# A change to a kernel

A Trainium2 kernel in raw Bass. Each change is traced through the code before it is run; then its result is given, and at the end why.

## The inputs

From the reference program:

~~~python
kernel_name = 'mk_decoder_postln_d1_seqx_r2_33f22c'
~~~

The reference program's inputs, by name, type and shape:

~~~text
x: float32 [8, 100, 512]
ctx_1024: float32 [8, 722, 512]
L0_attn_key: float32 [1024, 4, 512]
L0_attn_value: float32 [1024, 4, 512]
L0_attn_u_w: float32 [1024, 512]
L0_attn_u_b: float32 [1024]
L0_attn_v_w: float32 [1024, 512]
L0_attn_v_b: float32 [1024]
L0_attn_o_w: float32 [512, 1024]
L0_attn_o_b: float32 [512]
L0_attn_pos: float32 [8, 1023]
L0_attn_zero: float32 [8, 1]
L0_attn_neg: float32 [8, 1023]
L0_xattn_Wq: float32 [512, 512]
L0_xattn_bq: float32 [512]
L0_xattn_Wk: float32 [512, 512]
L0_xattn_bk: float32 [512]
L0_xattn_Wv: float32 [512, 512]
L0_xattn_bv: float32 [512]
L0_xattn_Wo: float32 [512, 512]
L0_xattn_bo: float32 [512]
L0_ffn_W1: float32 [8, 2048, 512]
L0_ffn_W2: float32 [8, 512, 2048]
L0_ffn_Wr: float32 [8, 512]
~~~

## The kernel

This version passes the check below. Parts that the changes do not touch are left out, as marked.

~~~python
from collections import namedtuple
import numpy as np
import concourse.bass as bass
from concourse import mybir
F32 = mybir.dt.float32
F32R = mybir.dt.float32r
I32 = mybir.dt.int32
ALU = mybir.AluOpType
ACT = mybir.ActivationFunctionType
AX = mybir.AxisListType.X
P = 128
N, L, D = 8, 100, 512
T = N * L
HT = T // 2
KD = D // P
TILES = -(-T // P)
# ... lines 17 to 24 left out
E, DFF = 8, 2048
CAPS = (240, 240, 240, 240, 240, 184, 152, 128)
CMAX = CAPS[0]
CT = -(-CMAX // P)
CE = CAPS[1]
LATE = (2, 5, 3, 7, 4, 6)
FINAL = len(LATE) - 1
CF = CAPS[LATE[FINAL]]
MAX_OVER = 7
POS1 = MAX_OVER + 1
# ... lines 35 to 40 stand in the diff
HF = CF // 2
AHEAD = 3
NPICK = 9
RING = 4
# ... lines 45 to 47 left out
WO_FROM = 3
WARM = 5
WARM_LAST = 5
WARM_RANK = 9
# ... lines 52 to 60 stand in the diff
FIRST = 12
ORDER = [(1, 0), (1, 1), (2, 0), (1, 2), (2, 1), (1, 3), (2, 2), (2, 3)]
PER = len(ORDER)
EXTRA = 2
FIRST_LOOP = FIRST + PER - 1
TURN = [(1, 0), (2, 3), (1, 1), (2, 0), (1, 2), (2, 1), (1, 3), (2, 2)]
LATE_PIECES = len(LATE) * PER + 1
assert FIRST % RING == 0 and PER % RING == 0
Late = namedtuple("Late", "n")
def rows(t):
    return min(P, T - t * P)
# ... lines 72 to 78 stand in the diff
            offset = top[0]
            top[0] += -(-int(np.prod(shape[1:])) * 4 // 32) * 32
        return nc.alloc_sbuf_tensor_at(name, list(shape), dt, offset=offset)
    FEAT = KD * T * 4
# ... lines 83 to 109 left out
    moe_top = [region_a]
    def sb_moe(name, shape, dt=F32):
        o = moe_top[0]
        moe_top[0] += int(np.prod(shape[1:])) * 4
        assert moe_top[0] <= region_c
        return sb(name, shape, dt, o)
# ... lines 116 to 123 stand in the diff
    final_lo = sb("final_lo", [P, 2, D], F32R, region_a)
    pick_buf = [sb_moe(f"pick{i}", [P, D]) for i in range(4)]
    x2_hi = sb("x2_hi", [P, TILES, D], F32R, region_a + FEAT)
    x2_lo = sb("x2_lo", [P, TILES, D], F32R, region_a + FEAT + TILES * D * 4)
    slot0 = sb("slot0", [P, TILES, CMAX], F32R, region_a + FEAT + 2 * TILES * D * 4)
    assert region_a + FEAT + (2 * D + CMAX) * TILES * 4 <= region_c
# ... lines 130 to 136 left out
    ident = sb("ident", [P, P])
# ... lines 138 to 140 left out
    before = sb("before", [P, P])
# ... lines 142 to 144 left out
    zeros = sb("zeros", [P, D])
# ... lines 146 to 173 left out
    slots = sb("slots", [P, CMAX])
    n_over_blocks = sb("n_over_blocks", [P, 1], I32)
    row1 = sb("row1", [P, TILES], I32)
    row2 = sb("row2", [P, TILES], I32)
    gate1 = sb("gate1", [P, TILES])
    gate2 = sb("gate2", [P, TILES])
    gate_f = sb("gate_f", [P, TILES])
# ... lines 181 to 186 stand in the diff
        o = router_top[0]
        router_top[0] += -(-int(np.prod(shape[1:])) * 4 // 32) * 32
        assert router_top[0] <= region_c + 2 * FEAT
        return sb(name, shape, dt, o)
    S3 = [P, TILES, E]
    logits = sb_router("logits", S3)
    lg_exp = sb_router("lg_exp", S3)
# ... lines 194 to 217 left out
    n_over = sb_router("n_over", [P, E])
    over_sum = sb_router("over_sum", [P, E, E])
    over_end = sb_router("over_end", [P, E])
    jump = sb_router("jump", [P, E])
    past = sb_router("past", [P, POS1, E])
    of_over = sb_router("of_over", [P, POS1])
    at1 = sb_router("at1", [P, TILES])
# ... lines 225 to 230 stand in the diff
    holders = sb("holders", [P, TILES, CF], F32, holders_at)
    bank = nc.alloc_psum_tensor("bank", [P, 8, 512], F32)
    def sem(name):
        return nc.alloc_semaphore(name)
# ... lines 235 to 269 left out
    g1_mm, cross_out, h_sum = early_late("g1_mm"), early_late("cross_out"), early_late("h_sum")
    h_act, h_split_hi, h_split = early_late("h_act"), early_late("h_split_hi"), early_late("h_split")
    g2_mm, y_read, y_out = early_late("g2_mm"), early_late("y_read"), early_late("y_out")
    filled, loop_turned, early_out = sem("filled"), sem("loop_turned"), sem("early_out")
# ... lines 274 to 280 stand in the diff
    out_ready = sem("out_ready")
    out_ready_pool = sem("out_ready_pool")
    dve_step = sem("dve_step")
    V_ORDER = [0, 4, 5, 6, 1, 2, 3]
    X_PARTS = [(slice(0, 2), slice(0, HT)), (slice(2, KD), slice(0, HT)), (slice(0, KD), slice(HT, T))]
# ... lines 286 to 300 left out
    def after(g):
        return Late(g.n + 1) if isinstance(g, Late) else g + 1
    def cap(g):
        return CAPS[LATE[g.n]] if isinstance(g, Late) else CE
    def parts(c):
        n = -(-c // P)
        return [(s, s * c // n, c // n) for s in range(n)]
    def signal(pair, g, shift=0):
        return pair[1] if isinstance(g, Late) and g.n >= shift else pair[0]
# ... lines 310 to 314 left out
    def piece_slot(g, j):
        return (FIRST + ORDER.index(TURN[j])) % RING if is_first(g) else (FIRST_LOOP + j) % RING
# ... lines 317 to 323 left out
    def piece_loaded(g, j):
        slot = piece_slot(g, j)
# ... lines 326 to 337 left out
    def rows_out(n):
        return 16 * sum(len(parts(CAPS[LATE[m - 1]] if m else CE)) for m in range(n + 1))
# ... lines 340 to 342 left out
    with nc.Block() as block:
        @block.sync
        def _(sp):
            def load_piece(i):
                if i >= RING:
                    sp.wait_ge(w_lo, i - RING + 1)
                src = pieces[i] if i < FIRST else ffn_pieces[i - FIRST]
                sp.dma_start(raw[i % RING][:], src).then_inc(w_in[i % RING], 16)
            def load_x(c):
                ks, cols = X_PARTS[c]
                sp.dma_start(x_f[:, ks, cols], x_feat[:, ks, cols]).then_inc(xt_in[c], 16)
            load_x(0)
            sp.dma_start(raw[0][:, 0:1024], pieces[V0][:, 0:1024]).then_inc(v0_in, 16)
            load_x(1)
            sp.dma_start(raw[0][:, 1024:2048], pieces[V0][:, 1024:2048]).then_inc(w_in[0], 16)
            load_x(2)
            sp.dma_start(x[:, 0:FULL, :], x_tok[0:FULL * P].rearrange("(t p) d -> p t d", p=P)).then_inc(x_in, 16)
            sp.dma_start(x[0:LAST, FULL, :], x_tok[FULL * P:T]).then_inc(x_in, 16)
            load_piece(U0)
            sp.dma_start(v_bias[:], v_b.partition_broadcast(P)).then_inc(small_in, 16)
            sp.dma_start(ub_col[:], u_b).then_inc(small_in, 16)
            sp.dma_start(taps[:], mix_taps).then_inc(small_in, 16)
            sp.dma_start(bq_col[:], bq).then_inc(small_in, 16)
            sp.dma_start(bk_col[:], bk).then_inc(small_in, 16)
            sp.dma_start(wr[:], router_w).then_inc(small_in, 16)
            load_piece(U1)
            load_piece(V1)
            sp.dma_start(o_bias[:], o_b.partition_broadcast(P)).then_inc(o_bias_in, 16)
            load_piece(O0)
            sp.wait_ge(zero_set, 1)
            for r0 in range(0, ROWS, P):
                sp.dma_start(routed[r0:r0 + P], zeros[:]).then_inc(zeroed, 16)
# ... lines 375 to 377 left out
            sp.wait_ge(v_biased, 2 * TILES)
            sp.dma_start(att_bias[:], bv_bo.partition_broadcast(P)).then_inc(bias2_in, 16)
            for i in range(CTX1, FIRST):
                load_piece(i)
            def load_first(q):
                i = FIRST + q
                sp.wait_ge(w_lo, i - RING + 1)
                sp.dma_start(raw[i % RING][:], ffn_pieces[q]).then_inc(w_in[i % RING], 16)
            def source(j, mine, behind):
                which, q = TURN[j]
                expert = behind if (which, q) == (2, 3) else mine
                at = ORDER.index((which, q))
                if expert is None:
                    return ffn_pieces[at]
                return ffn_pieces[bass.ds(expert * PER + at, 1)].rearrange("a p n -> (a p) n")
            def load_ahead(g, j, from_):
                slot = piece_slot(g, j)
                sp.wait_ge(*piece_count(w_lo, w_lo_late, g, j - RING, blocks))
                sp.dma_start(raw[slot][:], from_).then_inc((w_in_late if isinstance(g, Late) else w_in)[slot], 16)
            def expert_at(pos):
                at = of_block[0:1, pos:pos + 1] if isinstance(pos, int) else of_block[0:1, bass.ds(pos, 1)]
# ... lines 399 to 405 stand in the diff
                load_first(q)
            sp.wait_ge(blocks_ready, 1)
            blocks = sp.value_load(n_over_blocks[0:1, 0:1], min_val=0, max_val=MAX_OVER) + 2
# ... lines 409 to 411 left out
            with sp.Fori(1, blocks) as g:
# ... lines 413 to 428 left out
            for t in range(TILES):
                if t in ON_POOL:
                    sp.wait_ge(out_ready_pool, ON_POOL.index(t) + 1)
                else:
                    sp.wait_ge(out_ready, t + 1 - sum(u < t for u in ON_POOL))
                sp.dma_start(out[t * P:t * P + rows(t)], x[0:rows(t), t, :]).then_inc(out_done, 16)
            sp.wait_ge(out_done, 16 * TILES)
        @block.gpsimd
        def _(pool):
            pool.memset(ident[:], 0.0).then_inc(consts, 1)
# ... lines 439 to 461 left out
            pool.memset(zeros[:], 0.0).then_inc(zero_set, 1)
# ... lines 463 to 465 left out
            for s in range(E):
                pool.memset(sizes[:, 0, :, s:s + 1], float(CAPS[s])).then_inc(consts, 1)
                pool.memset(sizes[:, 1, :, s:s + 1], float(OFF[s])).then_inc(consts, 1)
            pool.wait_ge(o_bias_in, 16)
            pool.tensor_scalar(o_bias[:], o_bias[:], 0.5, None, ALU.mult).then_inc(half_bias, 1)
# ... lines 471 to 473 left out
            for t in range(TILES):
                a = x[0:rows(t), t, :]
                pool.tensor_tensor(a, a, o_bias[0:rows(t)], ALU.add).then_inc(res1, 1)
            pool.wait_ge(bias2_in, 16)
            pool.wait_ge(x1t_mm, TILES)
            for r, ts in ((P, slice(0, FULL)), (LAST, slice(FULL, TILES))):
                a = x[0:r, ts, :]
                pool.tensor_tensor(a, a, bc(att_bias[0:r, 1:2, :], a.shape), ALU.add).then_inc(res2, 1)
            for n in range(N):
                for r in range(2):
                    pool.wait_ge(s_max, 2 * n + r + 1)
                    s = heads8(probs, n, r)
                    pool.tensor_tensor(s, s, bc(row_max[:, n % 2, 8 * r:8 * r + 8].unsqueeze(2), [L, 8, L]),
                                       ALU.subtract).then_inc(s_sub, 1)
# ... lines 488 to 499 left out
            for t in range(TILES):
                for to in (row1, row2):
                    pool.indirect_dma_start(
                        out=routed, out_offset=bass.IndirectOffsetOnAxis(ap=to[0:rows(t), t:t + 1], axis=0),
                        in_=x[0:rows(t), t, :], in_offset=None).then_inc(scattered, 16)
            pool.wait_ge(scattered, 32 * TILES)
            def gather(g):
# ... lines 507 to 510 left out
                for s, r0, r in parts(cap(g)):
                    at = LATE_ROW[g.n] if isinstance(g, Late) else position(g, blocks) * CE
                    pool.dma_start(xg[0:r, s, :], routed[bass.ds(at + r0, r)]).then_inc(signal(xg_in, g, 1), 16)
# ... lines 514 to 516 left out
            with pool.Fori(1, blocks) as g:
                gather(g + 1)
            for n in range(1, len(LATE)):
                gather(Late(n))
# ... lines 521 to 535 stand in the diff
                pool.tensor_scalar(a, a, less_mean[0:rows(t), t:t + 1], rstd3[0:rows(t), t:t + 1], ALU.add, ALU.mult)\
                    .then_inc(out_ready_pool, 1)
        @block.scalar
        def _(act):
            def split_hi(i):
# ... lines 541 to 543 left out
                act.activation(whi[i % RING][:], raw[i % RING][:], ACT.Copy).then_inc(w_hi, 1)
            def x_hi(c):
                ks, cols = X_PARTS[c]
                act.wait_ge(xt_in[c], 16)
                act.activation(xf_hi[:, ks, cols], x_f[:, ks, cols], ACT.Copy).then_inc(xf_hi_done, 1)
# ... lines 549 to 562 left out
            act.activation(whi[0][:, 0:1024], raw[0][:, 0:1024], ACT.Copy).then_inc(v0_hi, 1)
            x_hi(1)
            act.wait_ge(w_in[0], 16)
            act.activation(whi[0][:, 1024:2048], raw[0][:, 1024:2048], ACT.Copy).then_inc(w_hi, 1)
# ... lines 567 to 611 left out
            def kq(i):
# ... lines 613 to 615 left out
                to, frm = k_feat[:, j, hf * HT:(hf + 1) * HT], bank[:, 6 + i % 2, 0:HT]
                if c:
                    to = q_feat[:, j, :].rearrange("p (n l) -> p n l", n=N)[:, :, hf * L // 2:(hf + 1) * L // 2]
# ... lines 619 to 621 left out
            for i in range(8):
                kq(i)
                if i < TILES:
                    r = rows(i)
                    act.wait_ge(x1t_mm, i + 1)
                    act.activation(x1_hi[:, :, i * P:i * P + r],
                                   bank[:, 4 + i % 2, :].rearrange("p (k c) -> p k c", k=KD)[:, :, 0:r],
                                   ACT.Copy).then_inc(x1t_hi, 1)
# ... lines 630 to 638 left out
            def turned(n, r):
# ... lines 640 to 643 left out
                act.activation(probs_t[:, n % 2, r, :].rearrange("s (j c) -> s j c", j=2),
                               bank[0:L, b:b + 2, 0:G4 * L], ACT.Copy).then_inc(pt_done, 1)
# ... lines 646 to 672 left out
            def x2_out_of_psum(t):
                r = rows(t)
                act.wait_ge(x2t_mm, t + 1)
                act.activation(x2_feat[:, :, t * P:t * P + r],
                               bank[:, 4 + t % 2, :].rearrange("p (k c) -> p k c", k=KD)[:, :, 0:r],
                               ACT.Copy).then_inc(x2t_done, 1)
# ... lines 679 to 683 left out
            def x2_high(t):
                act.activation(x2_hi[0:rows(t), t, :], x[0:rows(t), t, :], ACT.Copy).then_inc(x2_hi_done, 1)
# ... lines 686 to 703 left out
            def xg_halves(g):
                for b in range(2):
                    act.wait_ge(*counted(xgt_mm, g, 2, b + 1, blocks, 1))
                    act.activation(xg_cat[:, 2 * b:2 * b + 2, 0, 0:cap(g)],
                                   bank[:, 6 + b, 0:2 * cap(g)].rearrange("p (k c) -> p k c", k=2), ACT.Copy)\
                       .then_inc(signal(xgt_hi, g, 1), 1)
            def cross_half(g, q, b):
                p, c = 2 * q + b, cap(g)
                act.wait_ge(*counted(g1_mm, g, 8, p + 1, blocks))
                if p >= 2 or not is_first(g):
                    act.wait_ge(*counted(h_sum, g, 8, p - 1, blocks))
                act.activation(cross[:, b, :, 0:c], bank[:, 2 * b:2 * b + 2, c:2 * c], ACT.Copy)\
                   .then_inc(signal(cross_out, g), 1)
            def hidden_silu(g, q, b):
                act.wait_ge(*counted(h_sum, g, 8, 2 * q + b + 1, blocks))
                a = hidden[:, q % 2, 2 * b:2 * b + 2, 0:cap(g)]
                act.activation(a, a, ACT.Silu).then_inc(signal(h_act, g), 1)
            def results_behind(g):
                late = isinstance(g, Late)
                n = len(parts(CAPS[LATE[g.n - 1]] if late and g.n else CE))
                read, stored = y_read[late], y_out[late]
                if late and g.n:
                    act.wait_ge(stored, rows_out(g.n - 1))
                else:
                    act.wait_ge(y_out[0], (blocks if late else g) * 32 - 16)
                act.wait_ge(*counted(g2_mm, g, 4, 0, blocks))
                act.activation(y_sb[:, 0:n, :], bank[:, 4:4 + n, :], ACT.Copy).then_inc(read, 1)
                act.wait_ge(read, g.n + 1 if late else g)
                if late:
# ... lines 733 to 740 stand in the diff
                act.activation(whi[i % RING][:], raw[i % RING][:], ACT.Copy).then_inc(w_hi, 1)
            def hi_ahead(g, j):
                if is_first(g):
                    stream_hi(FIRST + ORDER.index(TURN[j]) + AHEAD)
                    return
                slot = piece_slot(g, j + AHEAD)
                act.wait_ge(*piece_loaded(g, j + AHEAD))
                act.wait_ge(*step_behind(g, j, blocks))
                act.activation(whi[slot][:], raw[slot][:], ACT.Copy)\
                   .then_inc(w_hi_late if isinstance(g, Late) else w_hi, 1)
            def units(g, q, turn=False):
                cross_half(g, q, 0)
                hidden_silu(g, q, 0)
                cross_half(g, q, 1)
                if turn:
                    xg_halves(after(g))
                hidden_silu(g, q, 1)
            def short_units(g, q, turn=False):
# ... lines 759 to 766 left out
                act.wait_ge(*counted(g2_mm, g, 4, q - 1, blocks))
                act.activation(h_hi[:, q % 2, :, 0:c], hidden[:, q % 2, :, 0:c], ACT.Copy)\
                   .then_inc(signal(h_split_hi, g), 1)
            def share_out(part):
                act.wait_ge(share_mm, part + 1)
# ... lines 772 to 774 left out
            def block_of(g, share=None):
                hi_ahead(g, 0)
                units(g, 0)
                if not is_first(g):
                    hi_ahead(g, 1)
                    results_behind(g)
                hi_ahead(g, 2)
                units(g, 1)
                hi_ahead(g, 3)
                hi_ahead(g, 4)
                units(g, 2)
                if share is not None:
                    share_out(share)
                hi_ahead(g, 5)
                hi_ahead(g, 6)
                units(g, 3, turn=True)
                hi_ahead(g, 7)
# ... lines 792 to 803 left out
                    hi_ahead(g, 6)
                short_units(g, 3, turn=not final)
                if not final:
                    hi_ahead(g, 7)
# ... lines 808 to 814 stand in the diff
            for n in range(FINAL):
                if n in SHORT:
                    short_block(Late(n))
# ... lines 818 to 828 stand in the diff
                act.activation(pick_buf[t][0:r, :], x[0:r, t, :], ACT.Square, bias=less_mean[0:r, t:t + 1],
                               accum_out=ssq3[0:r, t:t + 1]).then_inc(ssq_done, 1)
                act.wait_ge(ssq_done, t + 1)
                act.activation(std3_col[0:r, t:t + 1], ssq3[0:r, t:t + 1], ACT.Sqrt, scale=1.0 / D,
                               bias=eps_col[0:r, :]).then_inc(std3, 1)
        @block.vector
        def _(dve):
            steps = [0]
            def link(ins):
                steps[0] += 1
                ins.then_inc(dve_step, 1)
                dve.wait_ge(dve_step, steps[0])
            def f(ap):
                return ap.bitcast(F32)
# ... lines 843 to 851 left out
            def v_scale(g, t):
# ... lines 853 to 856 left out
                dve.scalar_tensor_tensor(v_tok[0:r, t, :], bank[0:r, v_bank(g, t), :],
                                         scale_col[0:r, t:t + 1], v_bias[0:r, g * 512:(g + 1) * 512],
                                         ALU.mult, ALU.add).then_inc(v_biased, 1)
# ... lines 860 to 867 left out
            def gate(g, j):
# ... lines 869 to 877 left out
                dve.tensor_tensor(lo[:, j, :], u_feat[:, j, :], f(hi[:, j, :]), ALU.subtract).then_inc(y_lo, 1)
# ... lines 879 to 931 left out
            def norm_apply(t, std_done, done):
# ... lines 933 to 935 left out
                dve.tensor_scalar(x[0:r, t, :], x[0:r, t, :], mv[0:r, b, 0:1], rstd[0:r, b:b + 1],
                                  ALU.subtract, ALU.mult).then_inc(done, 1)
            def norm_factors(t, std_done, applied, ready):
# ... lines 939 to 943 left out
                dve.scalar_tensor_tensor(shift[0:r, b:b + 1], mv[0:r, b, 0:1], -1.0, rstd[0:r, b:b + 1],
                                         ALU.mult, ALU.mult).then_inc(ready, 1)
# ... lines 946 to 957 left out
            for t in range(TILES):
# ... lines 959 to 962 left out
                dve.tensor_tensor(x1_lo[:, :, t * P:t * P + r],
                                  bank[:, 4 + t % 2, :].rearrange("p (k c) -> p k c", k=KD)[:, :, 0:r],
                                  f(x1_hi[:, :, t * P:t * P + r]), ALU.subtract).then_inc(x1t_lo, 1)
# ... lines 966 to 990 left out
            def attended_lo(n):
                dve.wait_ge(at_hi, n + 1)
                mine = lambda a: a[:].rearrange("p k (l n) -> p k l n", n=N)[:, :, :, n]
                dve.tensor_tensor(mine(att_lo), bank[:, 7, 0:KD * L].rearrange("p (k c) -> p k c", k=KD),
                                  f(mine(att_hi)), ALU.subtract).then_inc(at_lo, 1)
# ... lines 996 to 1043 left out
            def ranked(t0, t1):
# ... lines 1045 to 1061 left out
                dve.scalar_tensor_tensor(sel[:, ts, :], rank[:, ts, :], 1.5, bc(valid[:, ts, :], [P, n, E]),
                                         ALU.is_lt, ALU.mult).then_inc(sel_done, 1)
# ... lines 1064 to 1089 left out
            dve.tensor_tensor(t_a[:], logits[:], col(r_col), ALU.subtract).then_inc(lg_shift, 1)
# ... lines 1091 to 1106 left out
            dve.tensor_scalar(of_block[:, 0:POS1], of_over[:], float(E - 1), None, ALU.min).then_inc(blocks_ready, 1)
# ... lines 1108 to 1118 left out
            with nc.allow_low_precision("whole numbers"):
                dve.tensor_reduce(row1[:], over[:], AX, ALU.add)
                dve.tensor_reduce(row2[:], over2[:], AX, ALU.add).then_inc(rows_ready, 1)
# ... lines 1122 to 1127 left out
            link(dve.tensor_tensor(over2[:], pick2[:], prob[:], ALU.mult))
            dve.tensor_reduce(gate1[:], over[:], AX, ALU.add)
            link(dve.tensor_reduce(gate2[:], over2[:], AX, ALU.add))
            link(dve.tensor_tensor(r_col[:], gate1[:], gate2[:], ALU.add))
            link(dve.reciprocal(r_col2[:], r_col[:]))
            dve.tensor_tensor(gate1[:], gate1[:], r_col2[:], ALU.mult)
            link(dve.tensor_tensor(gate2[:], gate2[:], r_col2[:], ALU.mult))
# ... lines 1135 to 1142 stand in the diff
                dve.tensor_scalar(place_f[:], place_f[:], float(1 - ROW_F), None, ALU.add)
                dve.tensor_tensor(in1[:], in1[:], gate1[:], ALU.mult)
                link(dve.tensor_tensor(in2[:], in2[:], gate2[:], ALU.mult))
                link(dve.tensor_tensor(gate_f[:], in1[:], in2[:], ALU.add))
# ... lines 1147 to 1151 left out
            def lo_ahead(g, j):
                if is_first(g):
                    stream_lo(FIRST + ORDER.index(TURN[j]) + AHEAD)
                    return
                slot = piece_slot(g, j + AHEAD)
                dve.wait_ge(*piece_count(w_hi, w_hi_late, g, j + AHEAD, blocks))
                dve.tensor_tensor(wlo[slot][:], raw[slot][:], f(whi[slot][:]), ALU.subtract)\
                   .then_inc(w_lo_late if isinstance(g, Late) else w_lo, 1)
            def xg_halves(g):
                c = cap(g)
                for b in range(2):
                    dve.wait_ge(*counted(xgt_hi, g, 2, b + 1, blocks, 1))
                    dve.tensor_tensor(xg_cat[:, 2 * b:2 * b + 2, 1, 0:c],
                                      bank[:, 6 + b, 0:2 * c].rearrange("p (k c) -> p k c", k=2),
                                      f(xg_cat[:, 2 * b:2 * b + 2, 0, 0:c]), ALU.subtract)\
                       .then_inc(signal(xgt_lo, g, 1), 1)
            def hidden_sum(g, q, b):
                c = cap(g)
                dve.wait_ge(*counted(cross_out, g, 8, 2 * q + b + 1, blocks))
                dve.tensor_tensor(hidden[:, q % 2, 2 * b:2 * b + 2, 0:c], bank[:, 2 * b:2 * b + 2, 0:c],
                                  cross[:, b, :, 0:c], ALU.add).then_inc(signal(h_sum, g), 1)
            def hidden_halves(g, q):
                half, c = q % 2, cap(g)
                dve.wait_ge(*counted(h_act, g, 8, 2 * q + 2, blocks))
                if q >= 2 or not is_first(g):
                    dve.wait_ge(*counted(g2_mm, g, 4, q - 1, blocks))
                dve.tensor_copy(h_hi[:, half, :, 0:c], hidden[:, half, :, 0:c]).then_inc(signal(h_split_hi, g), 1)
                dve.wait_ge(*counted(h_split_hi, g, 4, q + 1, blocks))
                dve.tensor_tensor(h_lo[:, half, :, 0:c], hidden[:, half, :, 0:c], f(h_hi[:, half, :, 0:c]),
                                  ALU.subtract).then_inc(signal(h_split, g), 1)
            def units(g, q, turn=False):
                hidden_sum(g, q, 0)
                hidden_sum(g, q, 1)
                if turn:
                    xg_halves(after(g))
# ... lines 1187 to 1199 stand in the diff
                last.then_inc(holders_done, 1)
            def block_of(g, extra=None):
                lo_ahead(g, 0)
                units(g, 0)
                if not is_first(g):
                    lo_ahead(g, 1)
                lo_ahead(g, 2)
                units(g, 1)
                lo_ahead(g, 3)
                if extra:
                    extra()
                lo_ahead(g, 4)
                units(g, 2)
                lo_ahead(g, 5)
                lo_ahead(g, 6)
                units(g, 3, turn=True)
                lo_ahead(g, 7)
# ... lines 1217 to 1219 left out
            def short_low(g, q):
                half, c = q % 2, cap(g)
                dve.wait_ge(*counted(h_split_hi, g, 4, q + 1, blocks))
                dve.tensor_tensor(h_lo[:, half, :, 0:c], hidden[:, half, :, 0:c], f(h_hi[:, half, :, 0:c]),
                                  ALU.subtract).then_inc(signal(h_split, g), 1)
            def short_block(g):
# ... lines 1226 to 1232 left out
                lo_ahead(g, 3)
                short_sums(g, 2)
                lo_ahead(g, 4)
                short_low(g, 2)
                lo_ahead(g, 5)
                short_sums(g, 3)
                xg_halves(after(g))
# ... lines 1240 to 1264 stand in the diff
            block_of(0, where_final)
            blocks = dve.value_load(n_over_blocks[0:1, 0:1], min_val=0, max_val=MAX_OVER) + 2
            with dve.Fori(1, blocks) as g:
                block_of(g)
# ... lines 1269 to 1281 stand in the diff
                return steps[0]
            def added_final(t):
                r = rows(t)
                dve.wait_ge(add_mm, t + 1)
                return step(dve.scalar_tensor_tensor(x[0:r, t, :], bank[0:r, OUT_BANK[t], :], gate_f[0:r, t:t + 1],
                                                     x[0:r, t, :], ALU.mult, ALU.add, accum_out=sum3[0:r, t:t + 1]))
            def mean_taken(t, added):
                r = rows(t)
                dve.wait_ge(dve_step, added)
                dve.tensor_scalar(less_mean[0:r, t:t + 1], sum3[0:r, t:t + 1], -1.0 / D, None, ALU.mult).then_inc(mean3, 1)
# ... lines 1292 to 1313 left out
        def _(pe):
            def wh(i, sub=512):
                return (whi[i % RING][:, 0:KD * sub].rearrange("p (k n) -> p k n", k=KD),
                        wlo[i % RING][:, 0:KD * sub].rearrange("p (k n) -> p k n", k=KD))
# ... lines 1318 to 1559 left out
            for t in range(TILES):
# ... lines 1561 to 1564 left out
                w_h, w_l = wh(WO)
# ... lines 1566 to 1595 left out
            def through_w1(g, q):
                j = TURN.index((1, q))
                slot = piece_slot(g, j)
# ... lines 1599 to 1602 left out
                w_h, w_l = wh(slot)
                for ft in range(4):
                    p = 2 * q + ft // 2
                    if ft % 2 == 0 and (p >= 2 or not is_first(g)):
                        pe.wait_ge(*counted(h_sum, g, 8, p - 1, blocks))
                    o = bank[:, 2 * (p % 2) + ft % 2, 0:2 * c]
                    def w_low(k):
                        pe.matmul(o[:, 0:c], w_l[:, k, ft * P:(ft + 1) * P], xg_cat[:, k, 0, 0:c],
                                  start=False, stop=False)
# ... lines 1612 to 1620 left out
                    if ft % 2:
                        mm.then_inc(signal(g1_mm, g), 1)
            def through_w2(g, q, slot, c):
                w = wh(slot)
                for s, r0, r in parts(c):
                    for ft in range(4):
                        mm = mm3(bank[0:r, 4 + s, :], [a[:, q % 2, ft, r0:r0 + r] for a in (h_hi, h_lo)],
                                 [a[:, ft, :] for a in w], q == 0 and ft == 0, q == 3 and ft == 3)
                return mm
            def own_w2(g, q):
                j = TURN.index((2, q))
                pe.wait_ge(*piece_count(w_lo, w_lo_late, g, j, blocks))
                pe.wait_ge(*counted(h_split, g, 4, q + 1, blocks))
                if q == 0 and is_first(g):
# ... lines 1635 to 1641 stand in the diff
                pe.wait_ge(*counted(h_split, g, 4, 0, blocks))
                through_w2(g, 3, piece_slot(g, 1), c).then_inc(signal(g2_mm, g, 1), 1)
            def select_block0():
                c = cap(0)
# ... lines 1646 to 1656 left out
            def turn_rows(g):
# ... lines 1658 to 1662 left out
                for b in range(2):
                    pe.wait_ge(*counted(xgt_lo, g, 2, b - 1, blocks, 1))
                    for k in range(2 * b, 2 * b + 2):
                        for s, r0, r in parts(c):
                            at = (k % 2) * c + r0
                            mm = pe.transpose(bank[:, 6 + b, at:at + r], xg[0:r, s, k * P:(k + 1) * P],
                                              ident[0:r, 0:r])
                    mm.then_inc(signal(xgt_mm, g, 1), 1)
            def share_turned(part):
                pe.wait_ge(holders_done, 1)
                k = HF
                for t in range(TILES):
                    r, at = rows(t), t % 4 * P
                    mm = pe.transpose(bank[0:k, 6 + t // 4, at:at + r], holders[0:r, t, part * k:part * k + k],
                                      ident[0:r, 0:r])
                mm.then_inc(share_mm, 1)
            def block_of(g, share=None, final=False):
                through_w1(g, 0)
                if not is_first(g):
                    last_w2_behind(g)
                through_w1(g, 1)
                own_w2(g, 0)
                if share is not None:
                    share_turned(share)
                through_w1(g, 2)
                own_w2(g, 1)
                through_w1(g, 3)
                if not final:
                    if share is not None:
                        pe.wait_ge(share_out_done, share + 1)
                    turn_rows(after(g))
                own_w2(g, 2)
            select_block0()
            block_of(0)
            blocks = pe.value_load(n_over_blocks[0:1, 0:1], min_val=0, max_val=MAX_OVER) + 2
            with pe.Fori(1, blocks) as g:
                block_of(g)
            for n in range(len(LATE)):
# ... lines 1701 to 1729 stand in the diff
           L0_xattn_Wk, L0_xattn_bk, L0_xattn_Wv, L0_xattn_bv, L0_xattn_Wo, L0_xattn_bo, L0_ffn_W1,
           L0_ffn_W2, L0_ffn_Wr):
    import concourse.bacc as bacc
    from concourse.bass_utils import run_bass_kernel_spmd
# ... lines 1734 to 1770 left out
~~~

## The check

Each version is built for the chip and then run in the instruction-level simulator with its race detector on. The run must end, and the outputs must be finite and agree with the reference within bounds. A version can fail by a data race, a semaphore race, a deadlock, NaN or inf, wrong values, a read of memory that it has not written, or a refusal by the build. The simulator fills memory that was never written with NaN and refuses most reads of bytes that still belong to an earlier tile.

## Change 1, to the kernel above

~~~diff
--- before.py
+++ after.py
@@ -35,6 +35,8 @@
 STEPS_OVER = -(-(T - min(CAPS)) // CE)
 LATE_ROW = [(POS1 + 1) * CE + sum(CAPS[s] for s in LATE[:n]) for n in range(len(LATE))]
 ROW_F = LATE_ROW[FINAL]
+ROW_L = LATE_ROW[FINAL - 1]
+CL = CAPS[LATE[FINAL - 1]]
 OFF = [0, POS1 * CE] + [LATE_ROW[LATE.index(s)] for s in range(2, E)]
 assert POS1 * CE % P == 0
 ROWS = -(-(ROW_F + CF) // P) * P
@@ -52,9 +54,9 @@
 WARM_SLOT = 3
 WARM_FILL = 8
 WARM_DRAIN = 4
-SHARE_IN = (2, 4)
+SHARE_IN = (1, 2)
 SHORT = (3,)
-OUT_BANK = (0, 1, 2, 3, 6, 7, 4)
+OUT_BANK = (4, 5, 6, 7, 0, 1, 2)
 ON_POOL = (0, 2, 4)
 MASKED = -1e30
 V0, U0, U1, V1, O0, O1, WK, CTX0, CTX1, WQ, WV, WO = range(12)
@@ -72,7 +74,8 @@
 def decoder_layer(nc, x_tok, x_feat, pieces, ffn_pieces, u_b, v_b, o_b, mix_taps, bq, bk, bv_bo,
                   router_w, out):
     routed = nc.dram_tensor("routed", (ROWS, D), F32, kind="Internal").ap()
-    expert_out = nc.dram_tensor("expert_out", (ROW_F + 1, D), F32, kind="Internal").ap()
+    expert_out = nc.dram_tensor("expert_out", (ROW_L + 1, D), F32, kind="Internal").ap()
+    late_out = nc.dram_tensor("late_out", (CL + 1, D), F32, kind="Internal").ap()
     top = [-(-nc.sbuf_base // 64) * 64]
     def sb(name, shape, dt=F32, offset=None):
         if offset is None:
@@ -116,8 +119,11 @@
     xg = sb_moe("xg", [P, CT, D])
     xg_cat = sb_moe("xg_cat", [P, KD, 2, CMAX], F32R)
     hidden = sb_moe("hidden", [P, 2, 4, CMAX])
-    h_hi = sb_moe("h_hi", [P, 2, 4, CMAX], F32R)
-    h_lo = sb_moe("h_lo", [P, 2, 4, CMAX], F32R)
+    h_cat = sb_moe("h_cat", [P, 2, 2, 4, CMAX], F32R)
+    h_hi, h_lo = h_cat[:, 0], h_cat[:, 1]
+    y_feat = sb("y_feat", [P, KD, CF], F32, moe_top[0] - 3 * 2 * 4 * CMAX * 4)
+    y_cross = sb("y_cross", [P, KD, CF], F32, moe_top[0])
+    assert KD * CF <= 4 * CMAX
     cross = sb_moe("cross", [P, 2, 2, CMAX])
     y_sb = sb_moe("y_sb", [P, CT, D])
     final_hi = sb("final_hi", [P, 2, D], F32R, moe_top[0] - 4 * CT * D)
@@ -181,6 +187,8 @@
     place_f = sb("place_f", [P, TILES])
     from1 = sb("from1", [P, TILES], I32)
     from2 = sb("from2", [P, TILES], I32)
+    from_l = sb("from_l", [P, TILES], I32)
+    gate_l = sb("gate_l", [P, TILES])
     assert top[0] <= nc.sbuf_usable_end, top[0]
     router_top = [region_c]
     def sb_router(name, shape, dt=F32):
@@ -225,6 +233,10 @@
     at2 = sb_router("at2", [P, TILES])
     in1 = sb_router("in1", [P, TILES])
     in2 = sb_router("in2", [P, TILES])
+    late1 = sb_router("late1", [P, TILES])
+    late2 = sb_router("late2", [P, TILES])
+    past1 = sb_router("past1", [P, TILES])
+    past2 = sb_router("past2", [P, TILES])
     share_t = sb_router("share_t", [P, 2, T], F32R)
     holders_at = router_top[0]
     pick_buf += [sb_router(f"pick{i}", [P, D]) for i in range(4, NPICK)]
@@ -274,7 +286,9 @@
     holders_done, share_mm, share_out_done = sem("holders_done"), sem("share_mm"), sem("share_out_done")
     share_done, final_read, final_split, add_mm = (sem(s) for s in
                                                    ("share_done", "final_read", "final_split", "add_mm"))
-    pick_in = [[sem(f"pick_in{t}_{c}") for c in range(2)] for t in range(TILES)]
+    yt_mm, yt_crossed, yt_done, final_turned = (sem(s) for s in ("yt_mm", "yt_crossed", "yt_done", "final_turned"))
+    pick_in = [sem(f"pick_in{i}") for i in range(NPICK)]
+    PICKS = [(t, c) for t in range(TILES) for c in range(2)] + [(t, 2) for t in range(TILES)]
     norm2 = sem("norm2")
     mean3, ssq_done, std3, rstd3_done, out_done = (sem(s) for s in
                                                    ("mean3", "ssq_done", "std3", "rstd3_done", "out_done"))
@@ -399,7 +413,8 @@
                 return sp.value_load(at, min_val=0, max_val=E - 1)
             for q in range(EXTRA):
                 load_first(q)
-            sp.dma_start(expert_out[ROW_F:ROW_F + 1], zeros[0:1, :]).then_inc(y_out[0], 16)
+            sp.dma_start(expert_out[ROW_L:ROW_L + 1], zeros[0:1, :]).then_inc(y_out[0], 16)
+            sp.dma_start(late_out[CL:CL + 1], zeros[0:1, :]).then_inc(filled, 16)
             for r0 in range(0, POS1 * CE, P):
                 sp.dma_start(expert_out[r0:r0 + P], zeros[:]).then_inc(filled, 16)
             for q in range(EXTRA, PER - 1):
@@ -521,15 +536,19 @@
             pool.wait_ge(y_out[0], blocks * 32 - 16)
             pool.sem_inc(early_out, 1)
             pool.wait_ge(early_out, 1)
-            pool.wait_ge(y_out[1], rows_out(FINAL))
-            for i in range(2 * TILES):
-                t, c = divmod(i, 2)
+            pool.wait_ge(y_out[1], rows_out(FINAL - 1))
+            for i, (t, c) in enumerate(PICKS):
+                if i == 2 * TILES:
+                    pool.wait_ge(y_out[1], rows_out(FINAL))
+                    pool.wait_ge(filled, POS1 * CE // P * 16 + 16)
+                if i == 4:
+                    pool.wait_ge(share_mm, 2)
                 if i >= NPICK:
                     pool.wait_ge(share_done, i - NPICK + 1)
                 pool.indirect_dma_start(
-                    out=pick_buf[i % NPICK][0:rows(t), :], out_offset=None, in_=expert_out,
-                    in_offset=bass.IndirectOffsetOnAxis(ap=(from2 if c else from1)[0:rows(t), t:t + 1], axis=0))\
-                    .then_inc(pick_in[t][c], 16)
+                    out=pick_buf[i % NPICK][0:rows(t), :], out_offset=None, in_=late_out if c == 2 else expert_out,
+                    in_offset=bass.IndirectOffsetOnAxis(ap=(from1, from2, from_l)[c][0:rows(t), t:t + 1], axis=0))\
+                    .then_inc(pick_in[i % NPICK], 16)
             for t in ON_POOL:
                 a = x[0:rows(t), t, :]
                 pool.wait_ge(rstd3_done, t + 1)
@@ -733,8 +752,9 @@
                     at = LATE_ROW[g.n - 1] if g.n else POS1 * CE
                 else:
                     at = (position(g, blocks) - 1) * CE
+                to, at = (late_out, 0) if late and g.n == FINAL else (expert_out, at)
                 for s, r0, r in parts(CAPS[LATE[g.n - 1]] if late and g.n else CE):
-                    act.dma_start(expert_out[bass.ds(at + r0, r)], y_sb[0:r, s, :]).then_inc(stored, 16)
+                    act.dma_start(to[bass.ds(at + r0, r)], y_sb[0:r, s, :]).then_inc(stored, 16)
             def stream_hi(i):
                 act.wait_ge(w_in[i % RING], 16 * (i // RING + 1))
                 act.wait_ge(*released(i - RING))
@@ -808,7 +828,7 @@
             xg_halves(0)
             stream_hi(FIRST + 2)
             block_of(0)
-            act.wait_ge(filled, POS1 * CE // P * 16)
+            act.wait_ge(filled, POS1 * CE // P * 16 + 16)
             blocks = act.value_load(n_over_blocks[0:1, 0:1], min_val=0, max_val=MAX_OVER) + 2
             with act.Fori(1, blocks) as g:
                 block_of(g)
@@ -818,11 +838,19 @@
                 else:
                     block_of(Late(n), SHARE_IN.index(n) if n in SHARE_IN else None)
             short_block(Late(FINAL), final=True)
-            for s, r0, r in parts(CF):
-                if s == 0:
-                    act.wait_ge(g2_mm[1], 4 * len(LATE))
+            def final_high(j):
+                act.wait_ge(final_turned, j + 1)
+                if j == 0:
                     act.wait_ge(y_out[1], rows_out(FINAL))
-                act.activation(final_hi[0:r, s, :], bank[0:r, 4 + s, :], ACT.Copy).then_inc(final_read, 1)
+                b = 2 * (j % 2)
+                act.activation(final_hi[0:HF, :, j * P:(j + 1) * P], bank[0:HF, b:b + 2, 0:P], ACT.Copy).then_inc(final_read, 1)
+            act.wait_ge(h_sum[1], 8 * len(LATE))
+            for j in range(KD):
+                act.wait_ge(yt_mm, j + 1)
+                act.activation(y_cross[:, j, :], bank[:, 4 + j, CF:2 * CF], ACT.Copy).then_inc(yt_crossed, 1)
+                if j:
+                    final_high(j - 1)
+            final_high(KD - 1)
             for t in range(TILES):
                 r = rows(t)
                 act.wait_ge(mean3, t + 1)
@@ -1135,8 +1163,8 @@
             def where_final():
                 dve.tensor_copy(at1[:], row1[:])
                 link(dve.tensor_copy(at2[:], row2[:]))
-                dve.tensor_scalar(from1[:], at1[:], float(ROW_F), None, ALU.min)
-                dve.tensor_scalar(from2[:], at2[:], float(ROW_F), None, ALU.min)
+                dve.tensor_scalar(from1[:], at1[:], float(ROW_L), None, ALU.min)
+                dve.tensor_scalar(from2[:], at2[:], float(ROW_L), None, ALU.min)
                 dve.tensor_tensor(in1[:], at1[:], at2[:], ALU.is_gt)
                 dve.tensor_tensor(in2[:], at2[:], at1[:], ALU.is_gt)
                 link(dve.tensor_tensor(place_f[:], at1[:], at2[:], ALU.max))
@@ -1187,13 +1215,27 @@
                 hidden_halves(g, q)
             def add_shares(i0, i1):
                 for i in range(i0, i1):
-                    t, c = divmod(i, 2)
+                    t, c = PICKS[i]
                     r = rows(t)
-                    dve.wait_ge(pick_in[t][c], 16)
+                    dve.wait_ge(pick_in[i % NPICK], 16 * (i // NPICK + 1))
                     if c:
                         dve.wait_ge(share_done, i)
-                    dve.scalar_tensor_tensor(x[0:r, t, :], pick_buf[i % NPICK][0:r, :], (gate2 if c else gate1)[0:r, t:t + 1],
+                    dve.scalar_tensor_tensor(x[0:r, t, :], pick_buf[i % NPICK][0:r, :],
+                                             (gate1, gate2, gate_l)[c][0:r, t:t + 1],
                                              x[0:r, t, :], ALU.mult, ALU.add).then_inc(share_done, 1)
+            def where_late():
+                for at, late, past in ((at1, late1, past1), (at2, late2, past2)):
+                    dve.tensor_scalar(late[:], at[:], float(ROW_L), None, ALU.is_ge)
+                    dve.tensor_scalar(past[:], at[:], float(ROW_F), None, ALU.is_lt)
+                link(dve.memset(gate_l[:], 0.0))
+                dve.tensor_tensor(late1[:], late1[:], past1[:], ALU.mult)
+                link(dve.tensor_tensor(late2[:], late2[:], past2[:], ALU.mult))
+                dve.scalar_tensor_tensor(past1[:], at1[:], float(ROW_L + CL), late1[:], ALU.subtract, ALU.mult)
+                dve.scalar_tensor_tensor(past2[:], at2[:], float(ROW_L + CL), late2[:], ALU.subtract, ALU.mult)
+                dve.tensor_tensor(late1[:], late1[:], gate1[:], ALU.mult)
+                link(dve.tensor_tensor(late2[:], late2[:], gate2[:], ALU.mult))
+                dve.scalar_tensor_tensor(from_l[:], past1[:], float(CL), past2[:], ALU.add, ALU.add)
+                link(dve.tensor_tensor(gate_l[:], late1[:], late2[:], ALU.add))
             def final_holders():
                 for t in range(TILES):
                     last = dve.tensor_scalar(holders[:, t, :], slots[:, 0:CF], place_f[:, t:t + 1], None, ALU.is_equal)
@@ -1240,25 +1282,69 @@
                 lo_ahead(g, 6)
                 short_low(g, 3)
                 lo_ahead(g, 7)
+            def gathering_block(g):
+                lo_ahead(g, 0)
+                units(g, 0)
+                lo_ahead(g, 1)
+                lo_ahead(g, 2)
+                units(g, 1)
+                lo_ahead(g, 3)
+                lo_ahead(g, 4)
+                hidden_sum(g, 2, 0)
+                add_shares(0, 1)
+                hidden_sum(g, 2, 1)
+                add_shares(1, 2)
+                hidden_halves(g, 2)
+                lo_ahead(g, 5)
+                lo_ahead(g, 6)
+                hidden_sum(g, 3, 0)
+                add_shares(2, 3)
+                hidden_sum(g, 3, 1)
+                xg_halves(after(g))
+                hidden_halves(g, 3)
+                lo_ahead(g, 7)
+                add_shares(3, 5)
+            def feat_sum(j):
+                dve.wait_ge(yt_crossed, j + 1)
+                dve.tensor_tensor(y_feat[:, j, :], bank[:, 4 + j, 0:CF], y_cross[:, j, :], ALU.add).then_inc(yt_done, 1)
+            def final_low(j):
+                b = 2 * (j % 2)
+                dve.wait_ge(final_read, j + 1)
+                dve.tensor_tensor(final_lo[0:HF, :, j * P:(j + 1) * P], bank[0:HF, b:b + 2, 0:P],
+                                  f(final_hi[0:HF, :, j * P:(j + 1) * P]), ALU.subtract).then_inc(final_split, 1)
             def final_block(g):
                 lo_ahead(g, 0)
+                add_shares(5, 6)
                 short_sums(g, 0)
+                add_shares(6, 8)
                 short_low(g, 0)
                 lo_ahead(g, 1)
+                add_shares(8, 10)
                 short_sums(g, 1)
                 lo_ahead(g, 2)
                 short_low(g, 1)
+                add_shares(10, 12)
                 lo_ahead(g, 3)
-                add_shares(0, 2)
+                add_shares(12, 14)
                 short_sums(g, 2)
                 lo_ahead(g, 4)
                 short_low(g, 2)
                 lo_ahead(g, 5)
-                add_shares(2, 6)
+                add_shares(14, 16)
                 short_sums(g, 3)
-                add_shares(6, 8)
+                add_shares(16, 17)
                 short_low(g, 3)
-                add_shares(8, 2 * TILES)
+                add_shares(17, 19)
+                feat_sum(0)
+                add_shares(19, 20)
+                feat_sum(1)
+                final_low(0)
+                feat_sum(2)
+                final_low(1)
+                add_shares(20, 21)
+                feat_sum(3)
+                final_low(2)
+                final_low(3)
             dve.wait_ge(w_lo, FIRST + 2)
             xg_halves(0)
             stream_lo(FIRST + 2)
@@ -1269,13 +1355,11 @@
             for n in range(FINAL):
                 if n in SHORT:
                     short_block(Late(n))
+                elif n == FINAL - 1:
+                    gathering_block(Late(n))
                 else:
-                    block_of(Late(n), final_holders if n == 0 else None)
+                    block_of(Late(n), {0: final_holders, 1: where_late}.get(n))
             final_block(Late(FINAL))
-            for s, r0, r in parts(CF):
-                dve.wait_ge(final_read, s + 1)
-                dve.tensor_tensor(final_lo[0:r, s, :], bank[0:r, 4 + s, :], f(final_hi[0:r, s, :]), ALU.subtract)\
-                   .then_inc(final_split, 1)
             def step(ins):
                 steps[0] += 1
                 ins.then_inc(dve_step, 1)
@@ -1635,7 +1719,42 @@
                     pe.wait_ge(rows_ready, 1)
                 elif q == 0:
                     pe.wait_ge(y_read[isinstance(g, Late)], g.n + 1 if isinstance(g, Late) else g)
-                through_w2(g, q, piece_slot(g, j), cap(g)).then_inc(signal(g2_mm, g), 1)
+                if isinstance(g, Late) and g.n == FINAL:
+                    feat_w2(q, piece_slot(g, j), CF).then_inc(g2_mm[1], 1)
+                else:
+                    through_w2(g, q, piece_slot(g, j), cap(g)).then_inc(signal(g2_mm, g), 1)
+            def feat_w2(q, slot, c):
+                w_h, w_l = wh(slot)
+                for j in range(KD):
+                    o = bank[:, 4 + j, 0:2 * c]
+                    dj = slice(j * P, (j + 1) * P)
+                    def w_low(ft):
+                        pe.matmul(o[:, 0:c], w_l[:, ft, dj], h_hi[:, q % 2, ft, 0:c], start=False, stop=False)
+                    for ft in range(4):
+                        last = ft == 3
+                        if last:
+                            w_low(ft)
+                        mm = pe.matmul(o.rearrange("p (x c) -> p x c", x=2), w_h[:, ft, dj],
+                                       h_cat[:, :, q % 2, ft, 0:c], start=(q == 0 and ft == 0), stop=(q == 3 and last))
+                        if not last:
+                            w_low(ft)
+                    if q == 3:
+                        mm.then_inc(yt_mm, 1)
+                        if j:
+                            feat_turned(j - 1)
+                if q == 3:
+                    feat_turned(KD - 1)
+                return mm
+            def feat_turned(j):
+                b = 2 * (j % 2)
+                if j == 0:
+                    pe.wait_ge(h_sum[1], 8 * len(LATE))
+                if j >= 2:
+                    pe.wait_ge(final_split, j - 1)
+                pe.wait_ge(yt_done, j + 1)
+                for s, r0, r in parts(CF):
+                    mm = pe.transpose(bank[0:r, b + s, 0:P], y_feat[:, j, r0:r0 + r], ident[:])
+                mm.then_inc(final_turned, 1)
             def last_w2_behind(g):
                 c = CAPS[LATE[g.n - 1]] if isinstance(g, Late) and g.n else CE
                 pe.wait_ge(*piece_count(w_lo, w_lo_late, g, 1, blocks))
@@ -1701,29 +1820,23 @@
                 block_of(Late(n), SHARE_IN.index(n) if n in SHARE_IN else None, n == FINAL)
             pe.wait_ge(w_lo_late, LATE_PIECES - AHEAD)
             pe.wait_ge(h_split[1], 4 * len(LATE))
-            through_w2(Late(FINAL), 3, piece_slot(Late(FINAL), PER), CF).then_inc(g2_mm[1], 1)
+            feat_w2(3, piece_slot(Late(FINAL), PER), CF)
             def add_final(t, a, s, first, last):
                 r = rows(t)
                 k = HF
                 return pe.matmul(bank[0:r, OUT_BANK[t], :], share_t[0:k, s, t * P:t * P + r], a[0:k, s, :],
                                  start=first, stop=last)
-            pe.wait_ge(h_sum[1], 8 * len(LATE))
-            pe.wait_ge(final_read, 1)
+            pe.wait_ge(yt_done, KD)
+            pe.wait_ge(final_read, KD)
             for t in range(2):
                 add_final(t, final_hi, 0, True, False)
-            pe.wait_ge(final_read, 2)
-            for t in range(2):
                 add_final(t, final_hi, 1, False, False)
-            pe.wait_ge(final_split, 1)
-            add_final(0, final_lo, 0, False, False)
+            pe.wait_ge(final_split, KD)
             for t in range(TILES):
-                if t == 0:
-                    pe.wait_ge(final_split, 2)
-                elif t >= 2:
+                if t >= 2:
                     add_final(t, final_hi, 0, True, False)
                     add_final(t, final_hi, 1, False, False)
-                if t:
-                    add_final(t, final_lo, 0, False, False)
+                add_final(t, final_lo, 0, False, False)
                 add_final(t, final_lo, 1, False, True).then_inc(add_mm, 1)
 def kernel(x, ctx_1024, L0_attn_key, L0_attn_value, L0_attn_u_w, L0_attn_u_b, L0_attn_v_w, L0_attn_v_b,
            L0_attn_o_w, L0_attn_o_b, L0_attn_pos, L0_attn_zero, L0_attn_neg, L0_xattn_Wq, L0_xattn_bq,
~~~

### Trace

1. Hunks in order.
   - Constants: `ROW_L`, `CL`; `SHARE_IN` (2,4)→(1,2); `OUT_BANK` becomes (4,5,6,7,0,1,2).
   - DRAM: `expert_out` shrinks to `ROW_L + 1` rows; new `late_out`.
   - SBUF: `h_cat` replaces `h_hi`/`h_lo`; aliases `y_feat`, `y_cross`; new `from_l`, `gate_l`, `late1/2`, `past1/2`.
   - Semaphores: `yt_mm`, `yt_crossed`, `yt_done`, `final_turned`; `pick_in` becomes one per pick buffer; `PICKS` has 21 entries.
   - sync: zero rows for both DRAM tensors, one more `filled` increment.
   - gpsimd: picks start earlier, third group from `late_out`.
   - scalar: last store redirected; `filled` wait raised; `final_high`.
   - vector: `where_late`, `gathering_block`, `feat_sum`, `final_low`, new `add_shares` split.
   - tensor: `feat_w2`, `feat_turned`, new closing waits.

2. Rows. LATE=(2,5,3,7,4,6), so `LATE_ROW` is 2160, 2400, 2584, 2824, 2952, 3192. ROW_L=2952, CL=240, ROW_F=3192, CF=152, HF=76. `expert_out` has 2953 rows; the store for Late(3)'s expert ends at 2824+128=2952. Late(4)'s 240 rows go to `late_out` at 0 and 120, below its zero row 240. Every access is in bounds.

3. Indices. `from1` = min(at1, 2952), so a late or final row reads the zero row. In `where_late`, `late1` is 1 for 2952≤at1<3192, and `past1` becomes (at1−3192)·late1. `from_l` = past1+240+past2 gives at1−2952, or 240 when neither is late. A token's two experts differ, so at most one term is non-zero. Example: at1=2952 gives 0; at1=3191 gives 239. `gate_l` takes the matching gate. All values are below 2^24, so the Vector engine's fp32 arithmetic is exact.

4. Same-engine reads in `where_late`. The Trainium skill's VectorE page warns that a following read can be stale without a semaphore. The flags are followed by `link(dve.memset(gate_l[:], 0.0))`, the products by a linked one, and `past`/`late` by the linked `late2` multiply. Each link waits on the last instruction of an in-order group. The overwrite of `past1` comes behind the linked `late2` product, whose wait covers its reader. `from_l` is followed by the linked `gate_l` sum. Closed.

5. Zero rows and counts. `y_out[0]` starts with 16 from row 2952, and blocks 1..blocks−1 add 32 each: 32·blocks−16, what gpsimd waits for. `filled` receives 15·16+16=256, the figure both scalar and gpsimd now demand. `zeros` was waited for by `sp.wait_ge(zero_set, 1)`. `rows_out(4)`=16·(2+2+2+2+1)=144 and `rows_out(5)`=176. Scalar waits for 144 itself before issuing the Late(5) store, so 144 cannot be reached by that store's early increments.

6. Pick semaphores. Pick i uses buffer and semaphore i%9, and the consumer waits 16·(i//9+1). Pick 9 is issued only after `share_done` 1, which follows the wait for pick 0. Pick 18 needs `share_done` 10, hence pick 9 consumed. So only one DMA is in flight per semaphore. Do two picks fill one count? No, `pool.wait_ge(share_done, i - NPICK + 1)` forbids it.

7. Pick buffers. `pick4`..`pick8` start at `holders_at`, over `holders`. Both transposes of `holders` raise `share_mm`, and gpsimd waits for 2 before pick 4. They now happen in Late(1) and Late(2), after `final_holders` in Late(0). Neither block is in SHORT=(3,), so scalar and tensor both pass the share. Banks 6 and 7 are protected from `turn_rows` by `share_out_done`.

8. Additions. For c=0 the tile is first touched; for c=1, i=2t+1 and `share_done` i covers the earlier add; for c=2, i=14+t likewise. The slices 0–1, 1–2, 2–3, 3–5, 5–6, 6–8, 8–10, 10–12, 12–14, 14–16, 16–17, 17–19, 19–20, 20–21 cover all 21 once. `from_l` is read by pick 14, issued after `share_done` 6, later than `where_late` in the vector queue.

9. Does `gathering_block` deadlock? Its first add needs `y_out[1]` at 144, stored by `results_behind(Late(4))`, which follows units 0 on scalar and `last_w2_behind` on tensor. Vector has passed units 0 and 1 by then. The chain needs no later vector instruction. Adds 14–15 need 176: `short_low(2)` has already required `own_w2(Late(5), 0)` through the h_hi wait on `g2_mm`, and that required `y_read` 6. The bodies of `gather` and part of `short_block` are left out; the printed order shows no cycle.

10. SBUF aliases. `y_feat` begins 23040 bytes before `cross`: hidden 7680 plus h_cat 15360, so at `hidden`. It is 2432 bytes, inside the 3840-byte half 0, last used by q=2. Tensor waits `h_split[1]` 24 before the q=3 product, so those readers precede `feat_sum`. `y_cross` lies over `cross` (2432 of 3840) and scalar waits `h_sum[1]` 48 first. `final_hi` lies over `y_sb`; `final_high(0)` waits for 176, so the store has read it. `final_lo` lies over `xg`, whose last transposes precede Late(5)'s matmuls.

11. `feat_w2`. `h_cat[:, :, q % 2, ft, 0:c]` is [128,2,152]; the output is 304 fp32 columns of bank 4+j, inside one 512-column bank. Weights [128,128] at `w_h[:, ft, dj]` give features on partitions. The opening matmul covers all 304 columns with start, then `w_low` adds to the first 152; the skill's PSUM page makes that clear and overwrite once per bank. With q=3 and ft=3, `w_low` comes before the stop. Hi·hi + lo·hi sits left and hi·lo right; `feat_sum` adds them. Correct.

12. Banks 4–7 before the first write. Banks 4 and 5 are covered by `y_read` 6. Banks 6 and 7 last held Late(5)'s turned rows, read by both `xg_halves`, whose output `xg_cat` feeds `through_w1(Late(5), 0)`; its wait lines are left out, but that data must be complete first. No turning follows in the final block.

13. The closing pipeline by hand. Tensor does j=0, j=1, then turn 0 into banks 0 and 1 after `h_sum` 48 and `yt_done` 1; j=2, turn 1 into banks 2 and 3; j=3, turn 2 after `final_split` 1; turn 3 after `final_split` 2. Scalar: cross 0, cross 1, high 0, cross 2, high 1, cross 3, high 2, high 3. Vector: sum 0, sum 1, low 0, sum 2, low 1, sum 3, low 2, low 3. Low 0 needs high 0, which needs turn 0; turn 2 needs low 0; cross 3 needs only `yt_mm` 4, raised before turn 2. No cycle. Scalar reads each bank before vector does, through `yt_crossed` or `final_read`, so no collision there.

14. Transposes. `y_feat[:, j, r0:r0 + r]` is [128,76], and `ident[:]` gives [76,128]. `parts(152)` is two of 76, matching HF and the two halves of `share_t`. `final_hi` takes two banks into [76,2,128] at column j·128. Shapes agree.

15. Output banks. Tiles 0 and 1 use banks 4 and 5 after `yt_done` 4. Tiles 2 and 3 use 6 and 7; tiles 4–6 use 0–2 after `final_split` 4, when both readers of banks 0–3 are done. Each tile keeps hi0, hi1, lo0, lo1 with one start and one stop. The removed wait on `g2_mm[1]` 24 is replaced by `yt_mm`. The last add to `x` precedes `feat_sum(3)` in the vector queue, whose `yt_done` leads to `add_mm`, so `added_final` sees it.

16. Space. Persistent growth is 64 bytes and router growth 128; the totals cannot be formed from the printed lines.

17. No fault was found. The riskiest access is the transposes' reuse of banks 0–3 while three engines work; `pe.wait_ge(final_split, j - 1)` and the closing `final_split` wait order it. The forecast is a pass, with some room for the omitted allocations and waits.

Verdict before the run: it passes the check (chance of passing: 83 in 100).

### Result

The version passed the check. It also gave the right result on a Trainium2 chip.

## Why change 1 passed

A near version read memory that it had not written, or went out of bounds:

~~~text
RuntimeError: Attempt to read data for sbuf tensor h_cat_87 (id: 44) accessed memory that's potentially conflicting with
  - h_hi_85 (line 84, 
~~~

From that version to this one:

~~~diff
--- before.py
+++ after.py
@@ -120,7 +120,6 @@
     xg_cat = sb_moe("xg_cat", [P, KD, 2, CMAX], F32R)
     hidden = sb_moe("hidden", [P, 2, 4, CMAX])
-    h_hi = sb_moe("h_hi", [P, 2, 4, CMAX], F32R)
-    h_lo = sb_moe("h_lo", [P, 2, 4, CMAX], F32R)
-    h_cat = sb("h_cat", [P, 2, 2, 4, CMAX], F32R, moe_top[0] - 2 * 2 * 4 * CMAX * 4)
+    h_cat = sb_moe("h_cat", [P, 2, 2, 4, CMAX], F32R)
+    h_hi, h_lo = h_cat[:, 0], h_cat[:, 1]
     y_feat = sb("y_feat", [P, KD, CF], F32, moe_top[0] - 3 * 2 * 4 * CMAX * 4)
     y_cross = sb("y_cross", [P, KD, CF], F32, moe_top[0])
~~~

The easiest place to break is the new read in `feat_w2`, `h_cat[:, :, q % 2, ft, 0:c]`. No instruction writes under the name `h_cat`: vector and scalar write `h_hi` and `h_lo`. In the passing version `h_hi, h_lo = h_cat[:, 0], h_cat[:, 1]` makes both names views of one allocation, so those writes fill the same tensor the matmul reads. `pe.wait_ge(*counted(h_split, g, 4, q + 1, blocks))` (q = 0 to 2) and `pe.wait_ge(h_split[1], 4 * len(LATE))` (q = 3) order them.

The near version allocated `h_hi` and `h_lo` as separate tensors and laid a third, `h_cat`, over them at `moe_top[0] - 2 * 2 * 4 * CMAX * 4`. The addresses were the same: 7680 + 7680 = 15360 bytes. The message names the pair: the read of `h_cat_87` conflicts with `h_hi_85`. The only printed reader of `h_cat` is `feat_w2`, so that is likely the read.

The deciding rule comes from the check's statement and the message: most reads of bytes that still belong to an earlier tile are refused, however well ordered. `y_feat` and `y_cross` also lie over other tensors, but they are written under their own names before they are read. Whether the near version computes correctly on a chip was not run.

The trace in hindsight. The recount gives `LATE_ROW` ending 2952, 3192; `rows_out` 144 and 176; `filled` 256; 21 picks; 2432 bytes each for `y_feat` and `y_cross`; and the same closing order in step 13. The forecast stands mainly on steps 5 to 10 and 13.

The gap lies in steps 10 and 11: they check bytes, shapes and order for the overlays and `h_cat`, but never say that `h_hi` and `h_lo` must be views of `h_cat` for its read to be allowed. Steps 9 and 12 rested partly on left-out lines (`gather`, part of `short_block`, the waits of `through_w1`), and step 16 could form no space total; the pass settles these for this version.

To carry over. When a change reads two neighbouring SBUF buffers through one combined operand, check that the writers' names are views of the very tensor that is read; most reads through one allocation of bytes that were written under another at the same addresses are refused by this check.
